# A change to a kernel

A Trainium2 kernel in raw Bass. Each change is traced through the code before it is run; then its result is given, and at the end why.

## The inputs

From the reference program:

~~~python
kernel_name = 'mk_flamingo_gated_d1_seqx_r2_3cc987'
~~~

The reference program's inputs, by name, type and shape:

~~~text
x: float32 [8, 512, 1024]
ctx_2048: float32 [8, 512, 1024]
g_xattn: float32 [1]
g_ffn: float32 [1]
L0_xattn_time_decay: float32 [1024]
L0_xattn_time_first: float32 [1024]
L0_ffn_w1: float32 [4096, 1024]
L0_ffn_b1: float32 [4096]
L0_ffn_w2: float32 [1024, 4096]
L0_ffn_b2: float32 [1024]
~~~

## The kernel

This version passes the check below. Parts that the changes do not touch are left out, as marked.

~~~python
import concourse.bass as bass
from concourse import mybir
from contextlib import ExitStack
F32 = mybir.dt.float32
BF16 = mybir.dt.bfloat16
ALU = mybir.AluOpType
ACT = mybir.ActivationFunctionType
AX = mybir.AxisListType.X
RMAX = bass.bass_isa.ReduceOp.max
class Chain:
    def __init__(self, eng, sem):
        self.eng, self.sem, self.base, self.n = eng, sem, 0, 0
    def __call__(self, ins):
        ins.then_inc(self.sem, 1)
        self.n += 1
        self.eng.wait_ge(self.sem, self.base + self.n)
    def enter(self, per_turn, turn):
        self.start = self.base + self.n
        self.base, self.n, self.per = self.start + per_turn * turn, 0, per_turn
    def leave(self, turns):
        assert self.n == self.per, (self.n, self.per)
        self.base, self.n = self.start + self.per * turns, 0
class Lagged(Chain):
    synced = 0
    def slot(self):
        if self.n - 1 > self.synced:
            self.eng.wait_ge(self.sem, self.base + self.n - 1)
        return self.n % 2
    def count(self, ins):
        ins.then_inc(self.sem, 1)
        self.n += 1
    def sync(self):
        self.eng.wait_ge(self.sem, self.base + self.n)
        self.synced = self.n
    def enter(self, per_turn, turn):
        super().enter(per_turn, turn)
        self.synced = 0
    def leave(self, turns):
        super().leave(turns)
        self.synced = 0
def ge(eng, sem, value):
    if not isinstance(value, int) or value > 0:
        eng.wait_ge(sem, value)
def flamingo_wkv_ffn(nc, x, ctx, g_xattn, g_ffn, time_decay, time_first, w1, b1, w2, b2, out):
    NB, T, D = x.shape
    I = w1.shape[0]
    P = 128
    NT = T // P
    NC = D // P
    NI = I // P
    HALF = D // 2
    CH = NC // 2
    NTB = NB
    G0 = 4
    NQ = NI // G0
    GT = 1024
    NG = NB * T // GT
    TB2 = 256
    NB2 = NB * T // TB2
    QMAX, QEPS, LNEPS = 127.0, 1e-8, 1e-5
    MAGIC = 12582912.0
    SHIFT, UCAP = 40.0, 87.0
    h_dram = nc.dram_tensor("h_spill", (NB2, P, NI, TB2), F32).ap()
    x2_dram = nc.dram_tensor("x2_spill", (NB, T, D), F32).ap()
    sw2_dram = nc.dram_tensor("sw2_row", (NC, P), F32).ap()
    def batch_view(t, b):
        return t[bass.ds(b, 1)].rearrange("o (t p) c -> p (o t) c", p=P)
    with ExitStack() as es:
        def sb(name, shape, dt):
            return es.enter_context(nc.sbuf_tensor(name, shape, dt))
        def sem(name):
            return es.enter_context(nc.semaphore(name))
        XS = NT * D
        A_W = 16384
        arena = sb("arena", [P, A_W + NB * XS], F32)
        def words(at, n):
            return arena[:, at:at + n]
        def x_at(b):
            return arena[:, bass.ds(A_W + b * XS, XS)].rearrange("p (t c) -> p t c", t=NT)
        V = [words(i * 2048, 2048).rearrange("p (t c) -> p t c", t=NT) for i in range(4)]
        EK = [words(8192 + i * 2048, 2048).rearrange("p (t c) -> p t c", t=NT) for i in range(2)]
        S_W = T + 2
        STATE = words(12288, 2 * S_W).rearrange("p (a s) -> p a s", a=2)
        ND = [words(13320 + i * 1024, 1024).rearrange("p (a s) -> p a s", a=2) for i in range(2)]
        Z = words(15368, T)
        def xqT(tb):
            return arena[:, bass.ds(tb * 2048, 2048)].bitcast(BF16).rearrange("p (c s) -> p c s", c=NC)
        HQ = [words(i * 4096, 4096).bitcast(BF16).rearrange("p (i s) -> p i s", i=NI) for i in range(2)]
        W1F0 = [words(i * D, D) for i in range(G0)]
        W1B0 = [words(8192 + i * 512, 512).bitcast(BF16) for i in range(G0)]
        X = [A_W + b * XS for b in range(NB)]
        ROWS = words(X[6] + 2048, P)
        W2T = words(X[0], 4 * XS).bitcast(BF16).rearrange("p (i h) -> p i h", i=NI)
        W1F = [words(X[4] + i * D, D) for i in range(2)]
        W1B = [words(X[4] + 2048 + i * 512, 512).bitcast(BF16) for i in range(2)]
        W1S = [words(a, 512).bitcast(BF16).rearrange("p (c i) -> p c i", c=NC)
               for a in (X[4] + 3072, X[4] + 3584, X[6], X[6] + 512)]
        W2F = words(X[5], I)
        HF = [words(X[4] + i * 2048, 2048) for i in range(4)]
        W2B = [words(X[6] + 1024 + i * 512, 512).bitcast(BF16) for i in range(2)]
        SROW = words(X[6] + 2048, D)
        BROW = words(X[6] + 3072, D)
        HST = [words(X[7] + i * GT, GT) for i in range(4)]
        X2B = [words(X[7] + i * D, D) for i in range(2)]
        T2B = [words(X[7] + (2 + i) * D, D) for i in range(2)]
        def h_ramp(tb):
            return arena[:, bass.ds(A_W - 2048 + tb * XS, 2048)].rearrange("p (i s) -> p i s", i=G0)
        w1T0 = sb("w1T0", [P, G0, NC, P], BF16)
        qb = sb("qb", [P, 2, D], BF16)
        identf = sb("identf", [P, P], F32)
        identb = sb("identb", [P, P], BF16)
        hmax = sb("hmax", [P, G0 * NTB + (NI - G0) * NG], F32)
        nm, ss, lv, rstd, rt, kb = (sb(n, [P, 2 * NT], F32) for n in
                                        ("nm", "ss", "lv", "rstd", "rt", "kb"))
        bns = sb("bns", [P, NT, 12], F32)
        bnm = sb("bnm", [P, NT, 2], F32)
        NTT = NB * NT
        nm2, ss2, mx2, rs2, tq2, qs, qo = (sb(n, [P, NTT], F32) for n in
                                           ("nm2", "ss2", "mx2", "rs2", "tq2", "qs", "qo"))
        cols = sb("cols", [P, 2 * NC + NI], F32)
        td, tf_, b1c = cols[:, 0:NC], cols[:, NC:2 * NC], cols[:, 2 * NC:2 * NC + NI]
        am1, sw1, iw1, sc1 = (sb(n, [P, 2 * G0], F32) for n in ("am1", "sw1", "iw1", "sc1"))
        am2, sw2 = (sb(n, [P, NC], F32) for n in ("am2", "sw2"))
        dec, eu, lsc, lbi = (sb(n, [P, NC], F32) for n in ("dec", "eu", "lsc", "lbi"))
        one = sb("one", [P, 24], F32)
        g2, tg = one[:, 0:2], one[:, 2:4]
        eps_c, magic_c = one[:, 4:5], one[:, 5:6]
        amr, ams, y0, y1, y2c, isx, sx = (one[:, i:i + 1] for i in range(6, 13))
        hmr, hms, sh, ish, tsh, iw2 = (one[:, i:i + 1] for i in range(13, 19))
        psum = es.enter_context(nc.psum_tensor("psum", [P, 8, 512], F32))
        def bank(k):
            return psum[:, k, :]
        def bank_t(k):
            return psum[:, k, :].bitcast(BF16).rearrange("p (c i) -> p c i", c=NC)
        SQ = psum[:, 6:8, :]
        SQ_LAST = (SQ, psum[:, 4:6, :])
        ident_f, ident_ok = sem("ident_f"), sem("ident_ok")
        const_ld, rows_zero, rows_T, w1a_ld = sem("const_ld"), sem("rows_zero"), sem("rows_T"), sem("w1a_ld")
        g_ld = sem("g_ld")
        x0_ld = [sem(f"x0_ld{t}") for t in range(NT)]
        x_ld = [sem(f"x_ld{i}") for i in range(2)]
        v_ld = [sem(f"v_ld{i}") for i in range(4)]
        tanh_ok, memset_ok, const_dve, const_ok = sem("tanh_ok"), sem("memset_ok"), sem("const_dve"), sem("const_ok")
        w1a_inv, w1a_b, w1a_t, w1_ready = sem("w1a_inv"), sem("w1a_b"), sem("w1a_t"), sem("w1_ready")
        bn_ready, x_r0, x_coef = sem("bn_ready"), sem("x_r0"), sem("x_coef")
        ek_ready, ekv_ready, ekv_dve = sem("ek_ready"), sem("ekv_ready"), sem("ekv_dve")
        bn2_ready = sem("bn2_ready")
        kv_T, scans, nd_ready, recip, y_ready, y_T, z_ready, x2_dve, x2_pool = (
            sem(n) for n in ("kv_T", "scans", "nd_ready", "recip", "y_ready", "y_T", "z_ready", "x2_dve", "x2_pool"))
        x2_sq, x2_max = sem("x2_sq"), sem("x2_max")
        x2_st, x2_st7 = sem("x2_st"), sem("x2_st7")
        v2_ready, r2_ready, am_ready, amr_ready, ylog_ready, q_coef = (
            sem(n) for n in ("v2_ready", "r2_ready", "am_ready", "amr_ready", "ylog_ready", "q_coef"))
        xn_ready, qb_ready, xq_T, xq_ready = (sem(n) for n in ("xn_ready", "qb_ready", "xq_T", "xq_ready"))
        mm1, gelu, h_max = sem("mm1"), sem("gelu"), sem("h_max")
        h_st = [sem(f"h_st{i}") for i in range(4)]
        w1_ld = [sem(f"w1_ld{i}") for i in range(2)]
        w1_inv, w1_b, w1_T = sem("w1_inv"), sem("w1_b"), sem("w1_T")
        w2_ld = sem("w2_ld")
        w2_inv, w2_b, w2_T, w2_ready = (sem(n) for n in ("w2_inv", "w2_b", "w2_T", "w2_ready"))
        sw2_st, srow_ld, brow_ld = sem("sw2_st"), sem("srow_ld"), sem("brow_ld")
        hm_ready, hmr_ready, h_coef, srow_ok, brow_ok = (
            sem(n) for n in ("hm_ready", "hmr_ready", "h_coef", "srow_ok", "brow_ok"))
        hf_ld = [sem(f"hf_ld{i}") for i in range(4)]
        hn_ready, hq_ready, mm2 = (sem(n) for n in ("hn_ready", "hq_ready", "mm2"))
        x2b_ld = [sem(f"x2b_ld{i}") for i in range(2)]
        x2b_ok, o_ready = sem("x2b_ok"), sem("o_ready")
        o_st = [sem(f"o_st{i}") for i in range(2)]
        dve_own, act_own = sem("dve_own"), sem("act_own")
        act_stat, pool_own = sem("act_stat"), sem("pool_own")
        act_steps, pool_steps, dve_steps = sem("act_steps"), sem("pool_steps"), sem("dve_steps")
        RAMP_GELU = G0 * NTB
        LAST = NB - 1
        EKV_DVE = (2, 3)
        SHARED = (1, 5, 6)
        def dve_chunks(b, c):
            return (NC - len(SHARED)) * b + c + 1 - sum(m <= c for m in SHARED)
        def pool_chunks(b, c):
            return len(SHARED) * b + sum(m <= c for m in SHARED)
        def wait_x2(eng, b, c):
            eng.wait_ge(x2_dve, dve_chunks(b, c))
            eng.wait_ge(x2_pool, pool_chunks(b, c))
        X_BN = {0: (0, 1), 1: (2,), 2: (3,)}
        X2_SUM, X2_SQUARE = {2: (0, 1), 3: (2,), 6: (3,)}, {3: 0, 4: 1, 5: 2, 6: 3}
        AHEAD = 2 * NT
        with nc.Block() as block:
            @block.sync
            def _(sp):
                def load_x(b, par):
                    sp.dma_start(x_at(b), batch_view(x, b)).then_inc(x_ld[par], 16)
                    load_v(b, par)
                def load_v(b, par):
                    for hf in range(2):
                        sp.dma_start(V[2 * par + hf], batch_view(ctx, b)[:, :, hf * HALF:(hf + 1) * HALF]
                                     ).then_inc(v_ld[2 * par + hf], 16)
                def load_x0(t):
                    sp.dma_start(x_at(0)[:, t, :], x[0, t * P:(t + 1) * P, :]).then_inc(x0_ld[t], 16)
                load_x0(0)
                for i, g in enumerate((g_xattn, g_ffn)):
                    sp.dma_start(g2[:, i:i + 1], g.rearrange("(a n) -> a n", a=1).to_broadcast([P, 1])
                                 ).then_inc(g_ld, 16)
                for t in range(1, NT):
                    load_x0(t)
                sp.wait_ge(rows_zero, 1)
                sp.dma_start(ROWS[0:NC, :], time_decay.rearrange("(c p) -> c p", p=P)).then_inc(const_ld, 16)
                sp.dma_start(ROWS[NC:2 * NC, :], time_first.rearrange("(c p) -> c p", p=P)).then_inc(const_ld, 16)
                sp.dma_start(ROWS[2 * NC:2 * NC + NI, :], b1.rearrange("(i p) -> i p", p=P)).then_inc(const_ld, 16)
                load_v(0, 0)
                load_x(1, 1)
                def store_x2(b, done):
                    wait_x2(sp, b, NC - 1)
                    sp.dma_start(batch_view(x2_dram, b), x_at(b)).then_inc(done, 16)
                def next_load(b, par):
                    sp.wait_ge(kv_T, NC * (b + 1))
                    load_x(b + 2, par)
                next_load(0, 0)
                with sp.Fori(0, 2) as it:
                    for k in range(2):
                        b = 2 * it + 1 + k
                        store_x2(b - 1, x2_st)
                        next_load(b, (1 + k) % 2)
                store_x2(4, x2_st)
                next_load(5, 1)
                store_x2(5, x2_st)
                sp.wait_ge(kv_T, NC * LAST)
                for i in range(G0):
                    sp.dma_start(W1F0[i], w1[i * P:(i + 1) * P, :]).then_inc(w1a_ld, 16)
                store_x2(6, x2_st)
                store_x2(7, x2_st7)
                def store_ramp(tb, k):
                    sp.wait_ge(gelu, G0 * (tb + 1))
                    for i in range(G0):
                        sp.dma_start(h_dram[bass.ds(2 * tb, 2), :, i, :].rearrange("t p s -> p t s"),
                                     h_ramp(tb)[:, i, :].rearrange("p (t s) -> p t s", t=2)
                                     ).then_inc(h_st[k], 16)
                for tb in range(NTB - 1):
                    store_ramp(tb, tb % 4)
                    if tb == 4:
                        for m in (4, 5):
                            sp.dma_start(W1F[m % 2], w1[m * P:(m + 1) * P, :]).then_inc(w1_ld[m % 2], 16)
                sp.wait_ge(w1_b, 1)
                sp.dma_start(W1F[0], w1[6 * P:7 * P, :]).then_inc(w1_ld[0], 16)
                sp.wait_ge(h_st[2], 2 * 16 * G0)
                sp.wait_ge(h_max, G0 * (NTB - 1))
                sp.dma_start(W2F, w2[0:P, :]).then_inc(w2_ld, 16)
                store_ramp(7, 3)
                def turn_dma(q, jj, last):
                    j = G0 * q + jj
                    if not last or jj == 0:
                        sp.wait_ge(w1_b, j - 2)
                        sp.dma_start(W1F[(jj + 3) % 2], w1[bass.ds((j + 3) * P, P), :]
                                     ).then_inc(w1_ld[(jj + 3) % 2], 16)
                    for tg in range(NG):
                        g = NG * (j - G0) + tg
                        sp.wait_ge(gelu, RAMP_GELU + g + 1)
                        sp.dma_start(h_dram[4 * tg:4 * tg + 4, :, bass.ds(j, 1), :].rearrange("t p o s -> p t (o s)"),
                                     HST[tg].rearrange("p (t s) -> p t s", t=4)).then_inc(h_st[tg], 16)
                        if tg == 2 and jj == (1 if last else 3):
                            sp.wait_ge(w2_b, 4 * q)
                            sp.dma_start(W2F, w2[bass.ds(q * P, P), :]).then_inc(w2_ld, 16)
                        if last and jj == G0 - 1 and tg == 1:
                            sp.wait_ge(w2_inv, NC)
                            sp.dma_start(sw2_dram.rearrange("c p -> p c"), sw2[:, :],
                                         allow_slow_non_contiguous=True).then_inc(sw2_st, 16)
                            for s in h_st:
                                sp.wait_ge(s, 2 * 16 * G0 + 16 * (NI - 8 - G0))
                            sp.wait_ge(w1_T, NI - G0)
                            sp.wait_ge(mm1, RAMP_GELU + NG * (NI - 2 - G0))
                            load_h_part(0, 0)
                            load_h_part(0, 1)
                        if last and jj == G0 - 1 and tg == 2:
                            sp.wait_ge(w2_b, 4 * NC)
                            load_h_part(0, 2)
                def load_h_part(B, k):
                    sp.dma_start(HF[k].rearrange("p (i s) -> p i s", i=8),
                                 h_dram[bass.ds(B, 1), :, 8 * k:8 * k + 8, :].rearrange("o p i s -> p (o i) s")
                                 ).then_inc(hf_ld[k], 16)
                with sp.Fori(1, NQ - 1) as q:
                    for jj in range(G0):
                        turn_dma(q, jj, False)
                sp.wait_ge(h_st[3], 2 * 16 * G0)
                sp.wait_ge(h_max, G0 * NTB)
                sp.dma_start(BROW, b2.rearrange("(a n) -> a n", a=1).to_broadcast([P, D])
                             ).then_inc(brow_ld, 16)
                for jj in range(G0):
                    turn_dma(NQ - 1, jj, True)
                for s in h_st:
                    sp.wait_ge(s, 2 * 16 * G0 + 16 * (NI - G0))
                load_h_part(0, 3)
                sp.wait_ge(sw2_st, 16)
                sp.dma_start(SROW, sw2_dram.rearrange("(a c) p -> a (c p)", a=1).to_broadcast([P, D])
                             ).then_inc(srow_ld, 16)
                sp.wait_ge(x2_st, 16 * 7)
                sp.wait_ge(x2_st7, 16)
                sp.wait_ge(h_max, RAMP_GELU + NG * (NI - G0))
                def load_h(B):
                    for k in range(4):
                        sp.wait_ge(hq_ready, 4 * (B - 1) + k + 1)
                        load_h_part(B, k)
                def x2_rows(t, B):
                    return t.rearrange("b s c -> (b s) c")[bass.ds(B * TB2, TB2), :]
                def load_x2(B, tt):
                    if not isinstance(B, int) or B > 0:
                        sp.wait_ge(o_st[tt], 16 * B)
                    sp.dma_start(X2B[tt], x2_rows(x2_dram, B)[tt * P:(tt + 1) * P, :]).then_inc(x2b_ld[tt], 16)
                def store_o(B, tt):
                    sp.wait_ge(o_ready, 2 * B + tt + 1)
                    sp.dma_start(x2_rows(out, B)[tt * P:(tt + 1) * P, :], X2B[tt]).then_inc(o_st[tt], 16)
                for tt in range(2):
                    load_x2(0, tt)
                load_h(1)
                with sp.Fori(1, NB2 - 1) as B:
                    load_h(B + 1)
                    for tt in range(2):
                        store_o(B - 1, tt)
                        load_x2(B, tt)
                for tt in range(2):
                    store_o(NB2 - 2, tt)
                    load_x2(NB2 - 1, tt)
                for tt in range(2):
                    store_o(NB2 - 1, tt)
                for tt in range(2):
                    sp.wait_ge(o_st[tt], 16 * NB2)
            @block.gpsimd
            def _(pool):
                nc.gpsimd.memset(ROWS, 0.0).then_inc(rows_zero, 1)
                nc.gpsimd.memset(identf[:, :], 0.0).then_inc(ident_f, 1)
                pool.wait_ge(ident_f, 1)
                nc.gpsimd.affine_select(out=identf[:, :], in_=identf[:, :], compare_op=ALU.not_equal, fill=1.0,
                                        base=0, pattern=[[-1, P]], channel_multiplier=1).then_inc(ident_f, 1)
# ... lines 331 to 333 left out
                def round_weights(dst, src, inv, done):
                    own(nc.gpsimd.tensor_scalar(src, src, inv, MAGIC, ALU.mult, ALU.add))
                    pool.sem_inc(pool_steps, 1)
                    nc.gpsimd.tensor_scalar(dst, src, 1.0, -MAGIC, ALU.mult, ALU.add).then_inc(done, 1)
                def link(ins):
                    own(ins)
                    pool.sem_inc(pool_steps, 1)
                def x_coefs(b, par):
                    c = slice(NT * par, NT * par + NT)
                    r_, v_, t_ = rstd[:, c], rt[:, c], lv[:, c]
                    pool.wait_ge(x_r0, b + 1)
                    pool.sem_inc(pool_steps, 1)
                    link(nc.gpsimd.tensor_scalar(v_, ss[:, c], 1.0 / D, LNEPS, ALU.mult, ALU.add))
                    link(nc.gpsimd.tensor_tensor(t_, r_, r_, ALU.mult))
                    link(nc.gpsimd.tensor_tensor(t_, t_, v_, ALU.mult))
                    link(nc.gpsimd.tensor_scalar(t_, t_, -0.5, 1.5, ALU.mult, ALU.add))
                    link(nc.gpsimd.tensor_tensor(r_, r_, t_, ALU.mult))
                    link(nc.gpsimd.tensor_tensor(kb[:, c], nm[:, c], r_, ALU.mult))
                    nc.gpsimd.tensor_scalar(kb[:, c], kb[:, c], 1.0, -SHIFT, ALU.mult, ALU.add).then_inc(x_coef, 1)
                POOL_LINKS = 6
                def ekv(b, gen, par, hf, tiles):
                    pool.wait_ge(v_ld[2 * par + hf], 16 * gen)
                    for t in tiles:
                        pool.wait_ge(ek_ready, NC * b + NT * hf + t + 1)
                        v = V[2 * par + hf][:, t, :]
                        nc.gpsimd.tensor_tensor(v, v, EK[hf][:, t, :], ALU.mult).then_inc(ekv_ready, 1)
                def divide(n, s):
                    pool.wait_ge(recip, n + 1)
                    nd = ND[s % 2]
                    nc.gpsimd.tensor_tensor(nd[:, 0, :], nd[:, 0, :], nd[:, 1, :], ALU.mult).then_inc(y_ready, 1)
                def residual(b, c):
                    pool.wait_ge(z_ready, pool_chunks(b, c))
                    pool.sem_inc(pool_steps, 1)
                    xs = x_at(b)[:, :, c * P:(c + 1) * P]
                    nc.gpsimd.tensor_tensor(xs, xs, Z.rearrange("p (t c) -> p t c", t=NT), ALU.add
                                            ).then_inc(x2_pool, 1)
                def batch(b, gen, gen_next, par, last):
                    for s in range(NC):
                        if s >= 2 and s - 2 in SHARED:
                            residual(b, s - 2)
                        elif s + NC - 2 in SHARED and not (isinstance(b, int) and b == 0):
                            residual(b - 1, s + NC - 2)
                        if s < 2:
# ... lines 377 to 381 left out
                        divide(NC * b + s, s)
                        if s == 3 and not last:
                            x_coefs(b + 1, 1 - par)
                        if last and s >= CH:
                            i = s - CH
                            pool.wait_ge(w1a_inv, i + 1)
                            pool.wait_ge(kv_T, NC * LAST + CH)
                            round_weights(W1B0[i], W1F0[i], iw1[:, i:i + 1], w1a_b)
                x_coefs(0, 0)
                ekv(0, 1, 0, 0, (0, 1))
                batch(0, 1, 1, 0, False)
                with pool.Fori(0, (NB - 2) // 2) as it:
                    own.enter(2 * POOL_LINKS, it)
                    batch(2 * it + 1, it + 1, it + 2, 1, False)
                    batch(2 * it + 2, it + 2, it + 2, 0, False)
                own.leave((NB - 2) // 2)
                batch(LAST, NB // 2, None, 1, True)
                for c in (NC - 2, NC - 1):
                    if c in SHARED:
                        residual(LAST, c)
                pool.wait_ge(am_ready, 1)
                nc.gpsimd.partition_all_reduce(ams, amr, P, RMAX).then_inc(amr_ready, 1)
                def round_w1(m, slot, k):
                    pool.wait_ge(w1_inv, m + 1)
                    ge(pool, w1_T, m - 1)
                    pool.sem_inc(pool_steps, 1)
                    round_weights(W1B[slot], W1F[slot], iw1[:, G0 + k:G0 + k + 1], w1_b)
                def round_w2(u, r, slot, k):
                    pool.wait_ge(w2_inv, r + 1)
                    ge(pool, w2_T, u - 1)
                    pool.sem_inc(pool_steps, 1)
                    round_weights(W2B[slot], W2F[:, k * D:(k + 1) * D], iw2, w2_b)
                pool.wait_ge(h_st[1], 2 * 16 * G0)
                pool.wait_ge(h_max, 6 * G0)
                round_w1(0, 0, 0)
                round_w1(1, 1, 1)
                def turn_pool(q, jj, last):
                    if not last or jj < 2:
                        round_w1(G0 * (q - 1) + jj + 2, jj % 2, (jj + 2) % G0)
                    if last:
                        for u in (2 * jj, 2 * jj + 1):
                            round_w2(G0 * (q - 1) + u, q - 1 + u // 4, u % 2, u % 4)
                    else:
                        round_w2(G0 * (q - 1) + jj, q - 1, jj % 2, jj)
                for jj in range(G0):
                    turn_pool(1, jj, False)
                with pool.Fori(2, NQ - 1) as q:
                    own.enter(2 * G0, q - 2)
                    for jj in range(G0):
                        turn_pool(q, jj, False)
                own.leave(NQ - 3)
                for jj in range(G0):
                    turn_pool(NQ - 1, jj, True)
                pool.wait_ge(hm_ready, 1)
                nc.gpsimd.partition_all_reduce(hms, hmr, P, RMAX).then_inc(hmr_ready, 1)
                def add_bias(B, tt):
                    pool.wait_ge(x2b_ld[tt], 16 * (B + 1))
                    nc.gpsimd.tensor_tensor(X2B[tt], X2B[tt], BROW, ALU.add).then_inc(x2b_ok, 1)
                pool.wait_ge(brow_ok, 1)
                with pool.Fori(0, NB2) as B:
                    for tt in range(2):
                        add_bias(B, tt)
            @block.scalar
            def _(act):
                own = Chain(act, act_own)
                stat = Lagged(act, act_stat)
                def apart():
                    act.sem_inc(act_steps, 1)
                def x_rsqrt(b, par):
                    c = slice(NT * par, NT * par + NT)
                    act.wait_ge(bn_ready, b + 1)
                    own(nc.scalar.activation(lv[:, c], ss[:, c], ACT.Ln, scale=1.0 / D, bias=eps_c))
                    nc.scalar.activation(rstd[:, c], lv[:, c], ACT.Exp, scale=-0.5).then_inc(x_r0, 1)
                def exp_k(b, par, hf, tiles):
                    act.wait_ge(x_coef, b + 1)
                    ge(act, kv_T, NC * (b - 1) + CH * (hf + 1))
                    apart()
                    for t in tiles:
                        c = NT * par + t
                        nc.scalar.activation(EK[hf][:, t, :], x_at(b)[:, t, hf * HALF:(hf + 1) * HALF], ACT.Exp,
                                             scale=rstd[:, c:c + 1], bias=kb[:, c:c + 1]).then_inc(ek_ready, 1)
                def x2_sums(b, tiles):
                    wait_x2(act, b, NC - 1)
                    for t in tiles:
                        k = stat.slot()
                        apart()
                        stat.count(nc.scalar.activation(qb[:, k, :], x_at(b)[:, t, :], ACT.Identity, scale=-1.0 / D,
                                                        accum_out=nm2[:, bass.ds(NT * b + t, 1)]))
                def x2_square(b, t):
                    stat.sync()
                    if t:
                        act.wait_ge(x2_max, NT * b + t)
                    apart()
                    nc.scalar.activation(SQ, x_at(b)[:, t, :].rearrange("p (a s) -> p a s", a=2), ACT.Square,
                                         bias=nm2[:, bass.ds(NT * b + t, 1)],
                                         accum_out=ss2[:, bass.ds(NT * b + t, 1)]).then_inc(x2_sq, 1)
                def scale_y(b, c):
                    act.wait_ge(y_T, NC * b + c + 1)
                    ge(act, x2_pool, pool_chunks(b, c) - 1)
                    nc.scalar.activation(Z, bank(4 + c % 2), ACT.Identity, scale=tg[:, 0:1]).then_inc(z_ready, 1)
                def reciprocal(n, s):
                    den = ND[s % 2][:, 1, :]
                    act.wait_ge(nd_ready, n + 1)
                    own(nc.scalar.activation(den, den, ACT.Ln, scale=lsc[:, s:s + 1]))
                    nc.scalar.activation(den, den, ACT.Exp, scale=-1.0, bias=lbi[:, s:s + 1]).then_inc(recip, 1)
                def batch(b, par, first, last):
                    for s in range(NC):
                        if s >= 2 and s - 2 in SHARED:
                            scale_y(b, s - 2)
                        elif s + NC - 2 in SHARED and not first:
                            scale_y(b - 1, s + NC - 2)
                        reciprocal(NC * b + s, s)
                        if s == 0:
                            exp_k(b, par, 1, (2, 3))
                        if not last:
                            if s == 3:
                                x_rsqrt(b + 1, 1 - par)
                            if s in (4, 5):
                                exp_k(b + 1, 1 - par, 0, (2 * s - 8, 2 * s - 7))
                            if s == 7:
                                exp_k(b + 1, 1 - par, 1, (0, 1))
                        if s in X2_SUM and not first:
                            x2_sums(b - 1, X2_SUM[s])
                        if s in X2_SQUARE and not first:
                            x2_square(b - 1, X2_SQUARE[s])
                act.wait_ge(g_ld, 32)
                nc.scalar.activation(tg, g2, ACT.Tanh).then_inc(tanh_ok, 1)
                nc.scalar.preload_act_table_set("natural_log_exp_and_others")
                act.wait_ge(memset_ok, 1)
                x_rsqrt(0, 0)
                act.wait_ge(const_dve, 1)
                own(nc.scalar.activation(dec[:, :], td[:, :], ACT.Exp))
                nc.scalar.activation(dec[:, :], dec[:, :], ACT.Exp, scale=-1.0).then_inc(const_ok, 1)
                nc.scalar.activation(eu[:, :], tf_[:, :], ACT.Exp).then_inc(const_ok, 1)
                own(nc.scalar.activation(lsc[:, :], lbi[:, :], ACT.Exp))
                exp_k(0, 0, 0, range(NT))
                exp_k(0, 0, 1, (0, 1))
                batch(0, 0, True, False)
                with act.Fori(0, (NB - 2) // 2) as it:
                    own.enter(2 * (NC + 1), it)
                    stat.enter(2 * NT, it)
                    batch(2 * it + 1, 1, False, False)
                    batch(2 * it + 2, 0, False, False)
                own.leave((NB - 2) // 2)
                stat.leave((NB - 2) // 2)
                batch(LAST, 1, False, True)
                for c in (NC - 2, NC - 1):
                    if c in SHARED:
                        scale_y(LAST, c)
                x2_sums(LAST, (0,))
                stat.sync()
                for t in range(NT):
                    c = NT * LAST + t
                    if t == 1:
                        act.wait_ge(bn2_ready, 1)
                    if t >= 2:
                        act.wait_ge(x2_max, c - 1)
                    nc.scalar.activation(SQ_LAST[t % 2], x_at(LAST)[:, t, :].rearrange("p (a s) -> p a s", a=2),
                                         ACT.Square, bias=nm2[:, c:c + 1], accum_out=ss2[:, c:c + 1]
                                         ).then_inc(x2_sq, 1)
                act.wait_ge(v2_ready, 1)
                own(nc.scalar.activation(rs2[:, :], tq2[:, :], ACT.Ln))
                nc.scalar.activation(rs2[:, :], rs2[:, :], ACT.Exp, scale=-0.5).then_inc(r2_ready, 1)
                act.wait_ge(amr_ready, 2)
                own(nc.scalar.activation(y0, ams, ACT.Ln))
                nc.scalar.activation(y0, y0, ACT.Exp, scale=-0.5).then_inc(ylog_ready, 1)
                def normalise(k):
                    xt = arena[:, bass.ds(A_W + k * D, D)]
                    nc.scalar.activation(xt, xt, ACT.Identity, scale=qs[:, bass.ds(k, 1)], bias=qo[:, bass.ds(k, 1)]
                                         ).then_inc(xn_ready, 1)
                def ramp_gelu(tb, i):
                    act.wait_ge(mm1, G0 * tb + i + 1)
                    apart()
                    nc.scalar.activation(h_ramp(tb)[:, i, :], bank(i), ACT.Gelu, scale=sc1[:, i:i + 1],
                                         bias=b1c[:, i:i + 1]).then_inc(gelu, 1)
                act.wait_ge(x2_st, 16 * 7)
                act.wait_ge(x2_st7, 16)
                act.wait_ge(q_coef, 1)
                for k in range(AHEAD):
                    normalise(k)
                act.wait_ge(q_coef, 2)
                with act.Fori(0, NTB - 2) as tb:
                    for i in range(G0):
                        ramp_gelu(tb, i)
                        normalise(NT * tb + i + AHEAD)
                for tb in (NTB - 2, NTB - 1):
                    for i in range(G0):
                        ramp_gelu(tb, i)
                        if NT * tb + i + AHEAD < NTT:
                            normalise(NT * tb + i + AHEAD)
                def group_gelu(q, jj, tg):
                    j = G0 * q + jj
                    g = NG * (j - G0) + tg
                    act.wait_ge(mm1, RAMP_GELU + g + 1)
                    act.wait_ge(h_st[tg], 2 * 16 * G0 + 16 * (j - G0))
                    act.wait_ge(h_max, RAMP_GELU + g - 3)
                    apart()
                    nc.scalar.activation(HST[tg].rearrange("p (a s) -> p a s", a=2),
                                         psum[:, 2 * (tg % 2):2 * (tg % 2) + 2, :], ACT.Gelu,
                                         scale=sc1[:, G0 + jj:G0 + jj + 1], bias=b1c[:, bass.ds(j, 1)]).then_inc(gelu, 1)
                with act.Fori(1, NQ) as q:
                    for jj in range(G0):
                        for g in range(NG):
                            group_gelu(q, jj, g)
                def scale_h(B, quarters):
                    for k in quarters:
                        act.wait_ge(hf_ld[k], 16 * (B + 1))
                        nc.scalar.activation(HF[k], HF[k], ACT.Identity, scale=ish, bias=magic_c).then_inc(hn_ready, 1)
                act.wait_ge(h_coef, 1)
                scale_h(0, range(1, 4))
                with act.Fori(1, NB2) as B:
                    scale_h(B, range(4))
            @block.vector
            def _(dve):
                own = Chain(dve, dve_own)
                def scan(n, s):
                    kv = psum[:, 2 * (s % 2):2 * (s % 2) + 2, :]
                    dve.wait_ge(kv_T, n + 1)
                    ge(dve, nd_ready, n)
                    nc.vector.tensor_copy(STATE[:, :, 0:1], kv[:, :, 0:1]).then_inc(scans, 1)
                    for a in range(2):
                        nc.vector.tensor_tensor_scan(out=STATE[:, a, 1:T + 1], data0=dec[:, s:s + 1].to_broadcast([P, T]),
                                                     data1=kv[:, a, :], initial=0.0, op0=ALU.mult, op1=ALU.add
                                                     ).then_inc(scans, 1)
                    dve.wait_ge(scans, 3 * n + 3)
                    ge(dve, y_T, n - 1)
                    nc.vector.scalar_tensor_tensor(out=ND[s % 2], in0=kv, scalar=eu[:, s:s + 1],
                                                   in1=STATE[:, :, 0:T], op0=ALU.mult, op1=ALU.add
                                                   ).then_inc(nd_ready, 1)
                def residual(b, n, s):
                    dve.wait_ge(y_T, n + 1)
                    xs = x_at(b)[:, :, s * P:(s + 1) * P]
                    nc.vector.scalar_tensor_tensor(out=xs, in0=bank(4 + s % 2).rearrange("p (t c) -> p t c", t=NT),
                                                   scalar=tg[:, 0:1], in1=xs, op0=ALU.mult, op1=ALU.add
                                                   ).then_inc(x2_dve, 1)
                def newton(r, v, t):
                    own(nc.vector.tensor_tensor(t, r, r, ALU.mult))
                    own(nc.vector.tensor_tensor(t, t, v, ALU.mult))
                    own(nc.vector.tensor_scalar(t, t, -0.5, 1.5, ALU.mult, ALU.add))
                    own(nc.vector.tensor_tensor(r, r, t, ALU.mult))
                def bn_half(b, t, a):
                    return nc.vector.bn_stats(bns[:, t, 6 * a:6 * a + 6], x_at(b)[:, t, a * HALF:(a + 1) * HALF])
                def bn_join(tiles):
                    dve.sem_inc(dve_steps, 1)
                    for t in tiles:
                        last_bn = nc.vector.bn_aggr(bnm[:, t, :], bns[:, t, :])
                    own(last_bn)
                def x_bn(b, gen, par, t):
                    if gen is None:
                        dve.wait_ge(x0_ld[t], 16)
                    else:
                        dve.wait_ge(x_ld[par], 16 * gen)
                    bn_half(b, t, 0)
                    return bn_half(b, t, 1)
                def x_moments(last_bn, par):
                    own(last_bn)
                    bn_join(range(NT))
                    c = slice(NT * par, NT * par + NT)
                    own(nc.vector.tensor_scalar(nm[:, c], bnm[:, :, 0], -1.0, None, ALU.mult))
                    nc.vector.tensor_scalar(ss[:, c], bnm[:, :, 1], float(D), None, ALU.mult
                                            ).then_inc(bn_ready, 1)
                X_LINKS = 3
                X2_BN = range(1, NT)
                def x2_bn(a):
                    wait_x2(dve, LAST, CH * (a + 1) - 1)
                    for t in X2_BN:
                        last_bn = bn_half(LAST, t, a)
                    if a:
                        own(last_bn)
                        bn_join(X2_BN)
                        nc.vector.tensor_scalar(nm2[:, NT * LAST + 1:NTT], bnm[:, 1:NT, 0], -1.0, None, ALU.mult
                                                ).then_inc(bn2_ready, 1)
                def w_scales(am, sw, inv):
                    own(nc.vector.tensor_scalar(sw, am, 1.0 / QMAX, QEPS, ALU.mult, ALU.max))
                    dve.sem_inc(dve_steps, 1)
                    return nc.vector.reciprocal(inv, sw)
                def prep_w1a(i):
                    dve.wait_ge(w1a_ld, 16 * G0)
                    own(nc.vector.tensor_reduce(am1[:, i:i + 1], W1F0[i], axis=AX, op=ALU.max,
                                                apply_absolute_value=True))
                    w_scales(am1[:, i:i + 1], sw1[:, i:i + 1], iw1[:, i:i + 1]).then_inc(w1a_inv, 1)
                def evict_w1a(i):
                    dve.wait_ge(w1a_t, i + 1)
                    nc.vector.tensor_copy(w1T0[:, i], bank_t(i)).then_inc(w1_ready, 1)
                def x2_largest(b, t):
                    dve.wait_ge(x2_sq, NT * b + t + 1)
                    nc.vector.tensor_reduce(mx2[:, bass.ds(NT * b + t, 1)], SQ, axis=mybir.AxisListType.XY, op=ALU.max
                                            ).then_inc(x2_max, 1)
                def batch(b, gen_next, par, first, last):
                    for s in range(NC):
                        n = NC * b + s
                        scan(n, s)
                        if s >= 2 and s - 2 not in SHARED:
                            residual(b, n - 2, s - 2)
                        elif s < 2 and s + NC - 2 not in SHARED and not first:
                            residual(b - 1, n - 2, s + NC - 2)
                        if s in X_BN and not last:
                            for t in X_BN[s]:
                                last_bn = x_bn(b + 1, gen_next, 1 - par, t)
                            if t == NT - 1:
                                x_moments(last_bn, 1 - par)
                        if last and 1 <= s <= G0:
                            prep_w1a(s - 1)
                        if s >= 4 and not first:
                            x2_largest(b - 1, s - 4)
                        if last and s == CH + 2:
                            x2_bn(0)
                own(nc.vector.memset(eps_c, LNEPS))
                own(nc.vector.memset(STATE[:, :, :], 0.0))
                nc.vector.memset(magic_c, MAGIC).then_inc(memset_ok, 1)
                for t in range(NT):
                    last_bn = x_bn(0, None, 0, t)
# ... lines 694 to 713 left out
                N = NC * NB
                for c in (NC - 2, NC - 1):
                    if c not in SHARED:
                        residual(LAST, N - NC + c, c)
                x2_bn(1)
                for t in range(NT):
                    dve.wait_ge(x2_sq, NT * LAST + t + 1)
                    nc.vector.tensor_reduce(mx2[:, NT * LAST + t:NT * LAST + t + 1], SQ_LAST[t % 2],
                                            axis=mybir.AxisListType.XY, op=ALU.max).then_inc(x2_max, 1)
                nc.vector.tensor_scalar(tq2[:, :], ss2[:, :], 1.0 / D, LNEPS, ALU.mult, ALU.add).then_inc(v2_ready, 1)
                dve.wait_ge(v2_ready, 1)
                dve.wait_ge(x2_max, NTT)
                own(nc.vector.reciprocal(qo[:, :], tq2[:, :]))
                own(nc.vector.tensor_tensor(qo[:, :], qo[:, :], mx2[:, :], ALU.mult))
# ... lines 728 to 742 left out
                def round_x(k, t):
                    dve.wait_ge(xn_ready, k + 1)
                    ge(dve, xq_T, k - 1)
                    tb_x = arena[:, bass.ds(A_W + k * D, D)]
                    nc.vector.tensor_scalar(qb[:, t % 2, :], tb_x, MAGIC, -MAGIC, ALU.add, ALU.add).then_inc(qb_ready, 1)
                def evict_x(tb, t):
                    dve.wait_ge(xq_T, NT * tb + t + 1)
                    nc.vector.tensor_copy(xqT(tb)[:, :, t * P:(t + 1) * P], bank_t(4 + t)).then_inc(xq_ready, 1)
                def ramp_max(tb, i):
                    c = G0 * tb + i
                    dve.wait_ge(gelu, c + 1)
                    nc.vector.tensor_reduce(hmax[:, bass.ds(c, 1)], h_ramp(tb)[:, i, :], axis=AX, op=ALU.max,
                                            apply_absolute_value=True).then_inc(h_max, 1)
                def prep_w1(m, slot, k, gen):
                    col = G0 + k
                    dve.wait_ge(w1_ld[slot], 16 * gen)
                    own(nc.vector.tensor_reduce(am1[:, col:col + 1], W1F[slot], axis=AX, op=ALU.max,
                                                apply_absolute_value=True))
                    own(w_scales(am1[:, col:col + 1], sw1[:, col:col + 1], iw1[:, col:col + 1]))
                    nc.vector.tensor_scalar(sc1[:, col:col + 1], sw1[:, col:col + 1], sx, None, ALU.mult).then_inc(w1_inv, 1)
# ... lines 763 to 798 left out
                def evict_w1(m, slot):
                    dve.wait_ge(w1_T, m + 1)
                    nc.vector.tensor_copy(W1S[slot], bank_t(6 + slot % 2)).then_inc(w1_ready, 1)
                def prep_w2(r):
                    dve.wait_ge(w2_ld, 16 * (r + 1))
                    c = bass.ds(r, 1)
                    own(nc.vector.tensor_reduce(am2[:, c], W2F, axis=AX, op=ALU.max, apply_absolute_value=True))
                    w_scales_last = w_scales(am2[:, c], sw2[:, c], iw2)
                    w_scales_last.then_inc(w2_inv, 1)
                W2_LINKS = 2
                def evict_w2(u, r, k):
                    dve.wait_ge(w2_T, u + 1)
                    nc.vector.tensor_copy(W2T[:, 8 * k:8 * k + 8, bass.ds(r * P, P)], bank_t(4 + k % 2)).then_inc(w2_ready, 1)
# ... lines 812 to 817 left out
                def group_max(q, jj, tg_):
                    g = NG * (G0 * (q - 1) + jj) + tg_
                    dve.wait_ge(gelu, RAMP_GELU + g + 1)
                    nc.vector.tensor_reduce(hmax[:, bass.ds(RAMP_GELU + g, 1)], HST[tg_], axis=AX, op=ALU.max,
                                            apply_absolute_value=True).then_inc(h_max, 1)
# ... lines 823 to 858 left out
                def round_h(B, k, par):
                    dve.wait_ge(hn_ready, 4 * B + k)
                    if not isinstance(B, int) or B >= 2:
                        dve.wait_ge(mm2, 2 * (B - 1))
                    nc.vector.tensor_scalar(HQ[par][:, 8 * k:8 * k + 8, :],
                                            HF[k].rearrange("p (i s) -> p i s", i=8), -MAGIC, None, ALU.add
                                            ).then_inc(hq_ready, 1)
                def finish(B, tt):
                    dve.wait_ge(mm2, 2 * B + tt + 1)
                    own(nc.vector.tensor_tensor(T2B[tt].rearrange("p (a s) -> p a s", a=2),
                                                psum[:, 2 * tt:2 * tt + 2, :],
                                                SROW.rearrange("p (a s) -> p a s", a=2), ALU.mult))
                    dve.wait_ge(x2b_ok, 2 * B + tt + 1)
                    nc.vector.tensor_tensor(X2B[tt], X2B[tt], T2B[tt], ALU.add).then_inc(o_ready, 1)
# ... lines 873 to 885 left out
                with dve.Fori(0, (NB2 - 2) // 2) as it:
                    own.enter(4, it)
                    for par in range(2):
                        B = 2 * it + 2 + par
# ... lines 890 to 897 left out
            def _(pe):
                def transposes(dst, src, n, ident):
                    for i in range(n):
                        last = nc.tensor.transpose(dst(i), src(i), ident)
                    return last
# ... lines 903 to 905 left out
                def kv_transpose(b, par, c):
                    n, hf, cc = NC * b + c, c // CH, c % CH
                    if cc == 0:
                        pe.wait_ge(ekv_ready, NC * b + NT * (hf + 1) - len(EKV_DVE))
                    ge(pe, nd_ready, n - 1)
                    for a, src in enumerate((V[2 * par + hf], EK[hf])):
                        last = transposes(lambda t: bank(2 * (c % 2) + a)[:, t * P:(t + 1) * P],
                                          lambda t: src[:, t, cc * P:(cc + 1) * P], NT, identf[:, :])
                    last.then_inc(kv_T, 1)
                def y_transpose(b, s):
                    pe.wait_ge(y_ready, NC * b + s + 1)
                    bb, c = (b, s - 2) if s >= 2 else (b - 1, s + NC - 2)
                    if not isinstance(bb, int) or bb >= 0:
                        if c in SHARED:
                            pe.wait_ge(z_ready, pool_chunks(bb, c))
                        else:
                            pe.wait_ge(x2_dve, dve_chunks(bb, c))
                    transposes(lambda t: bank(4 + s % 2)[:, t * P:(t + 1) * P],
                               lambda t: ND[s % 2][:, 0, t * P:(t + 1) * P], NT, identf[:, :]).then_inc(y_T, 1)
                def batch(b, par, first, last):
                    for s in range(NC):
                        if s < NC - 1:
                            kv_transpose(b, par, s + 1)
                        elif not last:
                            kv_transpose(b + 1, 1 - par, 0)
                        if s:
                            y_transpose(b, s - 1)
                        elif not first:
                            y_transpose(b - 1, NC - 1)
# ... lines 935 to 947 left out
                def xq_transpose(k, t):
                    pe.wait_ge(qb_ready, k + 1)
                    ge(pe, xq_ready, k - 3)
                    transposes(lambda c: bank_t(4 + t)[:, c, :], lambda c: qb[:, t % 2, c * P:(c + 1) * P], NC,
                               identb[:, :]).then_inc(xq_T, 1)
                def w1_transpose(m, slot):
                    pe.wait_ge(w1_b, m + 1)
                    pe.wait_ge(w1_ready, G0 + m - 1)
                    transposes(lambda c: bank_t(6 + slot)[:, c, :], lambda c: W1B[slot][:, c * P:(c + 1) * P], NC,
                               identb[:, :]).then_inc(w1_T, 1)
                def ramp_product(tb, i):
                    ge(pe, gelu, G0 * (tb - 1) + i + 1)
                    for c in range(NC):
                        last = nc.tensor.matmul(bank(i), w1T0[:, i, c, :], xqT(tb)[:, c, :],
                                                start=(c == 0), stop=(c == NC - 1))
                    last.then_inc(mm1, 1)
                def ramp(tb, more):
                    pe.wait_ge(xq_ready, NT * (tb + 1))
                    for i in range(G0):
                        ramp_product(tb, i)
                        if more:
                            for t in ((0, 1), (2,), (3,), ())[i]:
                                xq_transpose(NT * (tb + 1) + t, t)
                        elif i in (1, 2):
                            w1_transpose(i - 1, i - 1)
                pe.wait_ge(x2_max, NTT)
                for t in range(NT):
                    xq_transpose(t, t)
# ... lines 976 to 980 left out
                def w2_transpose(u, slot):
                    pe.wait_ge(w2_b, u + 1)
                    ge(pe, w2_ready, u - 1)
                    transposes(lambda c: bank_t(4 + slot)[:, c, :], lambda c: W2B[slot][:, c * P:(c + 1) * P], NC,
                               identb[:, :]).then_inc(w2_T, 1)
                def group_product(q, jj, tg_):
                    j = G0 * q + jj
                    g = NG * (j - G0) + tg_
                    if tg_ == 0:
                        pe.wait_ge(w1_ready, j + 1)
                    pe.wait_ge(gelu, RAMP_GELU + g - 1)
                    for c in range(NC):
                        for h in range(2):
                            last = nc.tensor.matmul(bank(2 * (tg_ % 2) + h), W1S[jj][:, c, :],
                                                    xqT(2 * tg_ + h)[:, c, :], start=(c == 0), stop=(c == NC - 1))
                    last.then_inc(mm1, 1)
                def turn_pe(q, jj, last):
                    for k in range(NG):
                        group_product(q, jj, k)
                    if not last or jj < 2:
                        w1_transpose(G0 * (q - 1) + jj + 2, jj % 2)
                    if last:
                        for u in (2 * jj, 2 * jj + 1):
                            w2_transpose(G0 * (q - 1) + u, u % 2)
                    else:
                        w2_transpose(G0 * (q - 1) + jj, jj % 2)
# ... lines 1007 to 1013 left out
                def block_product(B, par):
                    for tt in range(2):
                        ge(pe, o_ready, 2 * (B - 1) + tt + 1)
                        for i in range(NI):
                            if tt == 0 and i % 8 == 0:
                                pe.wait_ge(hq_ready, 4 * B + i // 8 + 1)
                            for h in range(2):
                                last = nc.tensor.matmul(bank(2 * tt + h), HQ[par][:, i, tt * P:(tt + 1) * P],
                                                        W2T[:, i, h * 512:(h + 1) * 512],
                                                        start=(i == 0), stop=(i == NI - 1))
                        last.then_inc(mm2, 1)
# ... lines 1025 to 1030 left out
_INS = ['x', 'ctx_2048', 'g_xattn', 'g_ffn', 'L0_xattn_time_decay', 'L0_xattn_time_first',
        'L0_ffn_w1', 'L0_ffn_b1', 'L0_ffn_w2', 'L0_ffn_b2']
def kernel(**inputs):
# ... lines 1034 to 1039 left out
    for name in _INS:
        a = _np.ascontiguousarray(inputs[name])
        arrays[f"in_{name}_dram"] = a
        args.append(nc.dram_tensor(f"in_{name}_dram", a.shape, _mybir.dt.from_np(a.dtype), kind="ExternalInput").ap())
    shape = inputs['x'].shape
    args.append(nc.dram_tensor("out_0_dram", shape, _mybir.dt.float32, kind="ExternalOutput").ap())
# ... lines 1046 to 1049 left out
~~~

## The check

Each version is built for the chip and then run in the instruction-level simulator with its race detector on. The run must end, and the outputs must be finite and agree with the reference within bounds. A version can fail by a data race, a semaphore race, a deadlock, NaN or inf, wrong values, a read of memory that it has not written, or a refusal by the build. The simulator fills memory that was never written with NaN and refuses most reads of bytes that still belong to an earlier tile. The race detector takes semaphore waits and drains, with what follows from them, as order. Queue order serves between TensorE's matmuls and transposes, except in the row-tile case below; on another engine it does not order a compute instruction's write after an earlier compute instruction's read, whatever the distance. It also counts as data races, when nothing orders them, two engines on one PSUM bank and 32-partition quadrant, reads included; two matmuls from different row tiles of one tiling mode into one bank and quadrant; and two Pool instructions in which different Q7 cores both read or both write the same 16 partitions, the cores being counted from each operand's start partition. A wait on an engine's compute instruction covers its earlier compute instructions. Most reads of SBUF or PSUM bytes last written under another tensor's name are refused, padding included.

## Change 1, to the kernel above

~~~diff
--- before.py
+++ after.py
@@ -172,7 +172,7 @@
         RAMP_GELU = G0 * NTB
         LAST = NB - 1
         EKV_DVE = (2, 3)
-        SHARED = (1, 5, 6)
+        SHARED = (0, 1, 5, 6, 7)
         def dve_chunks(b, c):
             return (NC - len(SHARED)) * b + c + 1 - sum(m <= c for m in SHARED)
         def pool_chunks(b, c):
@@ -534,8 +534,7 @@
                     c = NT * LAST + t
                     if t == 1:
                         act.wait_ge(bn2_ready, 1)
-                    if t >= 2:
-                        act.wait_ge(x2_max, c - 1)
+                    act.wait_ge(x2_max, c - min(t, 1))
                     nc.scalar.activation(SQ_LAST[t % 2], x_at(LAST)[:, t, :].rearrange("p (a s) -> p a s", a=2),
                                          ACT.Square, bias=nm2[:, c:c + 1], accum_out=ss2[:, c:c + 1]
                                          ).then_inc(x2_sq, 1)
~~~

### Trace

1. Hunk 1: `SHARED` goes from (1, 5, 6) to (0, 1, 5, 6, 7). Chunks 0 and 7 move from the DVE `residual` to ACT `scale_y` (banks 4 and 5 into `Z`) plus the Pool `residual`. The counts on `x2_dve`, `x2_pool` and `z_ready` change. Hunk 2: in the LAST squares, t=0 now waits `x2_max >= 28`, t=1 waits 28, t=2 waits 29 and t=3 waits 30. Previously only t=2 and t=3 waited. Banks 4 to 7 are involved.

2. Counts, with NC=8. `pool_chunks(b,c)` at c=0,1,5,6,7 gives 5b+1 to 5b+5. `dve_chunks` at c=2,3,4 gives 3b+1, 3b+2, 3b+3, and at c=7 gives 3b+3. DVE emits residuals at s=4,5,6 and none at s<2, so there are three per batch. ACT and Pool use the same order: s=2, 3, 7, then s=0 and s=1 of the next batch. The totals are 24 and 40. `ge(act, x2_pool, pool_chunks(b, c) - 1)` gives 0 for b=0, c=0 and is skipped, which is right for the first use of `Z`.

3. Is the single `Z` overwritten early? `scale_y(1,0)` waits `x2_pool >= 5`, the Pool read of chunk 7 of batch 0. Every write of Z waits for the preceding Pool read. Z's place is shared only with later `xqT(7)` and `h_ramp(0)`, and both follow `x2_pool >= 40`, through DVE `x2_bn(1)` and ACT `x2_sums`.

4. Banks 4/5 reuse. `y_transpose(b,2)` waits `z_ready >= 5b+1`; s=4,5,6 wait `x2_dve` 3b+1, 3b+2, 3b+3; s=7 waits `z_ready` 5b+3; the next batch's s=0 and s=1 wait 5b+4 and 5b+5. Each names the actual reader of that bank two chunks earlier.

5. Can Pool's write of chunk 0 meet `exp_k` still reading `x_at(b)`? ACT issues `exp_k(b, par, 1, (2, 3))` at s=0 and `scale_y(b,0)` at s=2. Pool waits on `z_ready` of the latter, and a wait on an ACT instruction covers earlier ones. The Pool operands start at partition 0, so cores keep their own partitions.

6. Deadlock, middle batch b. ACT s=1 `scale_y(b-1,7)` needs `y_T >= 8b`, from PE s=0, which needs `y_ready` from Pool's s=7 of batch b-1 and `z_ready` from ACT's s=7. ACT s=2 `scale_y(b,0)` needs PE s=1, which needs Pool's divide of s=0, and Pool's `residual(b-1,7)` at s=1, which needs only ACT s=1. `x2_sums` at s=2 needs `x2_pool >= 5b`, met at Pool s=1. No cycle appears. In LAST, `x2_bn(0)` at s=6 needs `x2_dve` 23 (done at s=4, s=5) and `x2_pool` 37 (Pool s=3), both earlier.

7. Orders lost with DVE's chunks 0, 6 and 7 (6 was already shared). DVE's own removed waits were `y_T` 8b at s=1 and 8b+1 at s=2; `ge(dve, y_T, n - 1)` in `scan` waits those same values.

8. Does ACT still know that DVE finished reading SQ? `x2_square(b-1, 0)` has no `x2_max` wait, and `x2_dve` now ends at s=6, before `x2_largest(b-2, 3)` at s=7 of batch b-1. However, ACT's `reciprocal(8b)` waits `nd_ready >= 8b+1`, a DVE instruction issued after that reduction. That line orders it.

9. In LAST no further scan follows: `nd_ready` 64 precedes `x2_largest(6,3)` at s=7. Here hunk 2 supplies `x2_max >= 28`, which is 7 batches of 4. DVE reaches 28 in its batch code, on `x2_sq` 28 from ACT s=6, before `x2_bn(1)`. The wait is reachable and closes SQ banks 6 and 7. t=2 and t=3 keep the old values 29 and 30.

10. The t=1 square writes banks 4 and 5, which ACT itself has just read for chunks 6 and 7. Queue order on ACT does not order a write after a read. `wait_x2(act, LAST, 7)` in `x2_sums` needs `x2_pool >= 40`, and that Pool instruction waited `z_ready` 40, so both reads have completed. DVE's chunk-4 read is covered by `x2_dve >= 24`. PE's later `xq_transpose` into banks 4 to 7 follows `x2_max >= 32`, which follows ACT's squares through `x2_sq`.

11. Readers of x2: SP, ACT and DVE all use `wait_x2`. `x2_bn(1)` waits 24 and 40; ACT and Pool issue the last two chunks after `batch(LAST...)`. The PE tail, Pool's s<2 lines and parts of DVE's tail are left out; `y_transpose(LAST, 7)` was needed before as well, since DVE consumed it. `tg` and `Z` operands are of kinds already legal for ACT and Pool.

12. No fault was found. The riskiest new access is the t=0 square into SQ after DVE's last loop reduction, closed by `act.wait_ge(x2_max, c - min(t, 1))`; next is the in-loop t=0 square, closed by `nd_ready`. The forecast is a pass, with the left-out tails as the residual risk.

Verdict before the run: it passes the check (chance of passing: 88 in 100).

### Result

The version passed the check.

## Why change 1 passed

A near version failed with a data race:

~~~text
PsumBankConflict: PSUM bank conflict (core 0): Activation WRITE(psum) and the earlier DVE READ(psum) both use PSUM bank 6, partitions 0-31, and nothing orders them: the earlier instruction is DVE instruction #444 and engine Activation is only synchronized with DVE instructions through #443.
Prior Instruction I-3305 : DVE TensorReduce wait:S[x2_sq]>=28 out=[dt.float32@mx2_set+27:[[32, 128], [1, 1]]] in=[dt.float32@psum_set+3072:[[4096, 128], [512, 2], [1, 512]]] op=AluOpType.max axis=AxisListType.XY  update:S[x2_max]++1
[cut]
~~~

From that version to this one:

~~~diff
--- before.py
+++ after.py
@@ -535,6 +535,5 @@
                     if t == 1:
                         act.wait_ge(bn2_ready, 1)
-                    if t >= 2:
-                        act.wait_ge(x2_max, c - 1)
+                    act.wait_ge(x2_max, c - min(t, 1))
                     nc.scalar.activation(SQ_LAST[t % 2], x_at(LAST)[:, t, :].rearrange("p (a s) -> p a s", a=2),
                                          ACT.Square, bias=nm2[:, c:c + 1], accum_out=ss2[:, c:c + 1]
~~~

The weak place is the first LAST square, which writes `SQ_LAST[0]`, that is `SQ`, banks 6 and 7. DVE's `x2_largest(6, 3)` reads `SQ` at s=7 of the last batch.

With `SHARED = (1, 5, 6)`, chunk 7 was a DVE `residual` issued after that batch. `wait_x2(act, LAST, NC - 1)` in `x2_sums` therefore covered the reduction as well. With (0, 1, 5, 6, 7) the last DVE residual is chunk 4 at s=6, so `x2_dve >= 24` comes before the reduction. `nd_ready` 64 does too, since `scan` precedes `x2_largest` at s=7.

The near version guarded only `if t >= 2:`. Its message names exactly this pair: an Activation write on bank 6 against the DVE TensorReduce #444, which waits `x2_sq` >= 28 and writes `mx2` element 27, with Activation synchronised only through #443. The instruction #443 is likely the `nd_ready` one.

The new line waits `x2_max >= 28` at t=0, the increment of that reduction. At t=1 the value is again 28; at t=2 and t=3 it stays 29 and 30. Inside the loop the square of tile 0 needs no such wait: `reciprocal` waits `nd_ready` from a scan issued after the reduction.

The rule that two engines on one bank and quadrant need an order comes from the check and the message; the PSUM page of the Trainium skill calls the same pair a hardware error.

The trace in hindsight. The forecast was right. Steps 8 and 9 decided it: `x2_dve` now ends at s=6, and `x2_max` 28 replaces the cover for banks 6 and 7. 

Step 7 is incomplete: the DVE `residual` of chunk 7 after the last batch, with its `y_T` wait of 64, also goes. The step lists only the waits at s=1 and s=2. It was that instruction whose `x2_dve` increment had covered the reduction in the passing kernel; the trace never names it as the old protection.

Step 11 left the PE tail, Pool's lines for s<2 and parts of DVE's tail unseen; the pass settles that doubt for the simulator.

To carry over. When work moves from one engine to another, check which earlier instructions of the first engine its completion count also covered, such as a PSUM read before a bank is rewritten, and find the wait that now covers each.
